# A change to a kernel

A Trainium2 kernel in raw Bass. Each change is traced through the code before it is run; then its result is given, and at the end why.

## The inputs

From the reference program:

~~~python
kernel_name = 'mk_early_fusion_d1_tok_img768_r4_188ae3'
~~~

The reference program's inputs, by name, type and shape:

~~~text
x: float32 [8, 3, 112, 112]
txt: float32 [8, 128, 192]
L0_tok_W: float32 [768, 192]
L0_tok_b: float32 [192]
L0_tok_positions: float32 [1, 192, 14, 14]
L0_tok_cls_embedding: float32 [1, 1, 192]
L0_attn_e: float32 [2, 512, 192]
L0_attn_p: float32 [2, 512, 192]
L0_attn_ln_w: float32 [192]
L0_attn_W_qk: float32 [12, 192]
L0_attn_W_o: float32 [192, 2304]
L0_attn_wte: float32 [50257, 192]
L0_ffn_gate_w: float32 [192, 16]
L0_ffn_gate_b: float32 [16]
L0_ffn_bias: float32 [16]
L0_ffn_Wu: float32 [16, 192, 128]
L0_ffn_bu: float32 [16, 128]
L0_ffn_Wg: float32 [16, 192, 128]
L0_ffn_bg: float32 [16, 128]
L0_ffn_Wd: float32 [16, 128, 192]
L0_ffn_bd: float32 [16, 192]
L0_ffn_sWu: float32 [192, 128]
L0_ffn_sbu: float32 [128]
L0_ffn_sWg: float32 [192, 128]
L0_ffn_sbg: float32 [128]
L0_ffn_sWd: float32 [128, 192]
L0_ffn_sbd: float32 [192]
~~~

## The kernel

This version passes the check below. Parts that the changes do not touch are left out, as marked.

~~~python
from contextlib import ExitStack
import numpy as np
import concourse.bass as bass
from concourse import mybir
F32 = mybir.dt.float32
F32R = mybir.dt.float32r
BF16 = mybir.dt.bfloat16
ALU = mybir.AluOpType
ACT = mybir.ActivationFunctionType
AX = mybir.AxisListType
P = 128
EPS = 1e-5
MASKED = -1e30
NEVER = -3e38
class Tally:
    def __init__(self, sem):
        self.sem, self.base, self.n = sem, 0, 0
    @property
    def at(self):
        return self.base + self.n
    def mark(self, ins):
        ins.then_inc(self.sem, 1)
        self.n += 1
    def restart(self, base):
        self.base, self.n = base, 0
def early_fusion_kernel(nc, x, txt, tok_W, tok_b, tok_pos, tok_cls, ln_w, W_qk, W_o, wte,
                        gate_w, gate_b, bias, Wu, bu, Wg, bg, Wd, bd, sWu, sbu, sWg, sbg, sWd, sbd, out):
    PAIRS, _, KX, _ = x.shape
    B = 2 * PAIRS
    NTXT, _, E = txt.shape
    NPOS = 49
    NIMG = 1 + NPOS
    S = NIMG + NTXT
    TAIL = S - P
    NH = W_qk.shape[1] // 2
    EB = E - P
    V = wte.shape[0]
    NE = Wu.shape[0]
    HID = Wu.shape[2]
    GRP = 4
    UPB = NH // GRP
    UPP = 2 * UPB
    SP = P + 64
    CW = 2 * S
    TT = 2 * TAIL
    COLS = [(0, P), (CW - P, P), (P, TT)]
    NCH = NH * E // P
    SCALE = float(E) ** -0.5
    WARM = 16
    WROWS = V // P
    WR = 14
    NCHUNK = WROWS // WR
    WREST = V - P * WROWS
    assert TAIL <= 64 and EB == 64 and HID == P and WROWS == WR * NCHUNK and NH == GRP * UPB
    assert PAIRS == 4 and KX == 6 and NPOS <= 64
    NT = 3 * PAIRS
    TG = NE // 2
    TOPK = 4
    ROUTE = 2.5
    NW = NE + 1
    with ExitStack() as ctx:
        def sb(name, shape, dt=F32):
            return ctx.enter_context(nc.sbuf_tensor(name, shape, dt))
        def sem(name):
            return ctx.enter_context(nc.semaphore(name))
        bank = [ctx.enter_context(nc.psum_tensor(f"bank{n}", [P, 512], F32)) for n in range(8)]
# ... lines 67 to 77 left out
        upper = sb("upper", [P, 1])
        sign = sb("sign", [P, 1])
        wtok = sb("wtok", [P, KX, E])
        postab = sb("postab", [P, E])
        tokb = sb("tokb", [P, E])
        area_a = sb("area_a", [P, 2 * NH * SP])
        area_b = sb("area_b", [P, 2 * NH * SP])
        def part_of(area, at, *shape):
            n = 1
            for d in shape[1:]:
                n *= d
            names = "abcd"[:len(shape) - 1]
            dims = {c: d for c, d in zip(names, shape[1:])}
            return area[0:shape[0], at:at + n].rearrange(f"p ({' '.join(names)}) -> p {' '.join(names)}", **dims)
        woT = sb("woT", [P, NCH, E])
        w2 = sb("w2", [P, 2, NH])
        w2a, w2b = w2[:, 0], w2[0:64, 1]
        lnw = sb("lnw", [P, E])
        gwa = sb("gwa", [P, NE])
# ... lines 97 to 102 left out
        R = sb("R", [P, NT, E])
        z = sb("z", [P, 2, 2, E])
        st = sb("st", [P, 4, 6])
        mv = sb("mv", [P, 4, 2])
        pause = sb("pause", [P, 1])
        ve = sb("ve", [P, 4])
        rs = sb("rs", [P, 4])
        xn = sb("xn", [P, 2, 2, E])
        xa = sb("xa", [P, 2, SP])
        xb = sb("xb", [P, 2, SP])
        qa = part_of(area_a, 0, P, 2, 3, NH, 64)
        qb = part_of(area_b, 0, P, 2, 3, NH, 64)
        nmax = sb("nmax", [P, 2, 6])
        psums = sb("psums", [P, 2, 6])
        rsum = sb("rsum", [P, 6])
        pm = sb("pm", [P, 2, GRP, P])
        pt = sb("pt", [P, 2, 2, S])
        pT0 = sb("pT0", [P, GRP, S])
        pT1 = sb("pT1", [P, GRP, TAIL])
        oT = sb("oT", [P, NCH, CW])
        ximg = oT[:].rearrange("p c t -> p (c t)")[:, 0:PAIRS * KX * P].rearrange("p (i k t) -> p i k t", i=PAIRS, k=KX)
# ... lines 124 to 126 left out
        cbc = sb("cbc", [P, E])
        fa = part_of(area_a, 0, P, PAIRS, CW)
        fb = part_of(area_a, PAIRS * CW, P, PAIRS, CW)
        xf = hin[:].rearrange("p b c e -> p (b c e)").rearrange("p (i t e) -> p i t e", i=PAIRS, t=3)
        lg = sb("lg", [P, NT, NE])
# ... lines 132 to 139 left out
        PAD = 8
# ... lines 141 to 152 left out
        with nc.sbuf_tensor("wacc", [P, 2, WR, E], F32) as wacc:
# ... lines 154 to 174 left out
        s_w2 = sem("s_w2")
        s_pad = sem("s_pad")
        var_ready = sem("var_ready")
        rstd_ready = sem("rstd_ready")
        z_ready = sem("z_ready")
        xn_ready = sem("xn_ready")
        xnT_psum = sem("xnT_psum")
        xnT_ready = sem("xnT_ready")
        qa_ready = sem("qa_ready")
        qb_ready = sem("qb_ready")
        scores_main = sem("scores_main")
        scores_tail = sem("scores_tail")
        max_main = sem("max_main")
        max_tail = sem("max_tail")
        exp_main = sem("exp_main")
        exp_tail = sem("exp_tail")
        prob_main = sem("prob_main")
# ... lines 192 to 237 left out
        WLOADS = 6
        DLOADS = 3
        block = ctx.enter_context(nc.Block())
        @block.sync
        def _(sp):
            TM = P - NIMG
            def text_in(n, b0, b1):
                sp.dma_start(hin[NIMG:P, b0:b1, 0, :], txt[0:TM, b0:b1, :]).then_inc(s_text[n], 16)
                sp.dma_start(hin[0:TAIL, b0:b1, 1, :], txt[TM:NTXT, b0:b1, :]).then_inc(s_text[n], 16)
# ... lines 247 to 264 left out
            def load_in(slot, up, gt):
                for c, w in enumerate((up, gt)):
                    sp.dma_start(wra[:, slot, c, :], w[0:P, :]).then_inc(w_in[slot], 16)
                    sp.dma_start(wrb[0:64, slot, c, :], w[P:E, :]).then_inc(w_in[slot], 16)
                    sp.dma_start(wrb[64:P, slot, c, :], w[P:E, :]).then_inc(w_in[slot], 16)
            def load_down(slot, dn, b1, b2):
                sp.dma_start(wdn[:, slot, :], dn).then_inc(wd_in[slot], 16)
                sp.dma_start(bcol[:, slot, 0:1], b1).then_inc(wd_in[slot], 16)
                sp.dma_start(bcol[:, slot, 1:2], b2).then_inc(wd_in[slot], 16)
            def routed_in(slot, e):
                load_in(slot, Wu[bass.ds(e, 1)].rearrange("a k h -> (a k) h"),
                        Wg[bass.ds(e, 1)].rearrange("a k h -> (a k) h"))
            def routed_down(slot, e):
                load_down(slot, Wd[bass.ds(e, 1)].rearrange("a k h -> (a k) h"),
                          bu[bass.ds(e, 1)].rearrange("a h -> h a"), bg[bass.ds(e, 1)].rearrange("a h -> h a"))
            def split_done(k):
                sp.wait_ge(wal_ready, k + 1)
                sp.wait_ge(wbs_ready, k + 1)
# ... lines 283 to 306 left out
        def _(pool):
# ... lines 308 to 349 left out
            own.mark(pool.tensor_copy(nregf[:], nregi[:]))
            pool.wait_ge(pool_own, own.at)
            own.mark(pool.tensor_tensor(nregf[:], nregf[:], shift[:], ALU.add))
            pool.wait_ge(pool_own, own.at)
            pool.memset(wts[:], 1.0).then_inc(s_const, 1)
            pool.wait_ge(s_const, 1)
            pool.memset(qb[64:P], 0.0).then_inc(s_pad, 1)
            pool.wait_ge(s_pad, 3)
            def rstd(n, count):
                pool.wait_ge(var_ready, count)
                pool.tensor_tensor(rs[:, 0:n], ve[:, 0:n], mhalf[:, 0:n], ALU.pow).then_inc(rstd_ready, 1)
            def add_rows(c):
                side = c % 2
                if c >= 2:
                    pool.wait_ge(wte_in[side], 16 * (c // 2))
                    pool.dma_start(wacc[:, side], wte_v[c], accum_op=ALU.add,
                                   max_dma_last_dim=4 * WR * E // 2).then_inc(wte_in[side], 16)
                else:
                    pool.dma_start(wacc[:, side], wte_v[c]).then_inc(wte_in[side], 16)
# ... lines 369 to 386 left out
            def x_lows(i):
                pool.wait_ge(xfT_act, 2 * i + 2)
                pool.tensor_tensor(xal[:, i], fa[:, i], xah[:, i].bitcast(F32), ALU.subtract).then_inc(x_low, 1)
                pool.wait_ge(xfT_dve, 2 * i + 2)
                pool.tensor_tensor(xbl[:, i], fb[:, i], xbh[:, i].bitcast(F32), ALU.subtract).then_inc(x_low, 1)
            for i in range(PAIRS - 1):
                rstd(3, PAIRS + i + 1)
            x_lows(0)
            x_lows(1)
            def w_low(slot, k):
                pool.wait_ge(wh_ready, 2 * k + 1)
                pool.tensor_tensor(wal[:, slot], wra[:, slot], wah[:, slot].bitcast(F32),
                                   ALU.subtract).then_inc(wal_ready, 1)
            w_low(0, 0)
            rstd(3, 2 * PAIRS)
            x_lows(2)
            x_lows(3)
            w_low(1, 1)
            with pool.Fori(0, NE // 2 - 1) as j:
                w_low(0, 2 * j + 2)
                w_low(1, 2 * j + 3)
            w_low(0, NE)
        @block.scalar
        def _(act):
            act.dma_start(wtok[:], tok_W).then_inc(s_tokw, 16)
            act.dma_start(w2[:], W_qk.rearrange("p (c h) -> p c h", c=2)).then_inc(s_small, 16)
            act.dma_start(postab[:], tok_pos).then_inc(s_pos, 16)
            act.dma_start(tokb[:], tok_b.rearrange("(a e) -> a e", a=1).broadcast_to([P, E])).then_inc(s_pos, 16)
            act.dma_start(lnw[:], ln_w.rearrange("(a e) -> a e", a=1).broadcast_to([P, E])).then_inc(s_small, 16)
            def turn_out(b, bt):
                act.wait_ge(xnT_psum, bt + 1)
                act.activation(xa[:, b, :], bank[7][:, 0:SP], ACT.Copy).then_inc(xnT_ready, 1)
                act.activation(xb[0:64, b, :], bank[7][0:64, SP:2 * SP], ACT.Copy).then_inc(xnT_ready, 1)
            def exps(u, U):
                sl = u % 2
                act.wait_ge(max_main, U + 1)
                for j in range(GRP):
                    last = act.activation(pm[:, sl, j, :], bank[0][:, j * P:(j + 1) * P], ACT.Exp,
                                          bias=nmax[:, sl, j:j + 1], accum_out=psums[:, sl, j:j + 1])
                last.then_inc(exp_main, 1)
                act.wait_ge(max_tail, U + 1)
                for k in range(2):
                    last = act.activation(pt[:, sl, k, :], bank[1][:, k * S:(k + 1) * S], ACT.Exp,
                                          bias=nmax[:, sl, 4 + k:5 + k], accum_out=psums[:, sl, 4 + k:5 + k])
                last.then_inc(exp_tail, 1)
            def prob_out(u, U):
                act.wait_ge(turned_main, U + 1)
                at = 0 if u < UPB else TAIL
                act.activation(pT0[:, :, at:at + P], bank[2][:, :].rearrange("p (j t) -> p j t", j=GRP),
                               ACT.Copy).then_inc(probT_main, 1)
            def mix_out(u, U):
                g, b = u % UPB, u // UPB
                act.wait_ge(pv_done, 3 * U + 1)
                act.activation(oT[:, 6 * g:6 * g + 2, b * S:(b + 1) * S],
                               bank[4][:, 0:2 * S].rearrange("p (j t) -> p j t", j=2), ACT.Copy).then_inc(ot_act, 1)
            def queries_b(b, bt, groups):
                for g in groups:
                    for h in range(GRP * g, GRP * g + GRP):
                        last = act.activation(qb[0:64, b, :, h, :], xb[0:64, b, :].rearrange("p (c t) -> p c t", c=3),
                                              ACT.Copy, scale=w2b[:, h:h + 1])
                    last.then_inc(qb_ready, 1)
            turn_out(0, 0)
            act.wait_ge(xnT_ready, 2)
            act.wait_ge(s_w2, 1)
            queries_b(0, 0, [0])
            turn_out(1, 1)
            queries_b(0, 0, [1])
            exps(0, 0)
            queries_b(0, 0, [2])
            act.wait_ge(xnT_ready, 4)
            queries_b(1, 1, range(UPB))
            def pair(i, last):
                U = UPP * i
                for u in range(UPP - 1):
                    exps(u + 1, U + u + 1)
                    if u >= 1:
                        mix_out(u - 1, U + u - 1)
                    if u == 3 and not last:
                        turn_out(0, 2 * i + 2)
                    prob_out(u, U + u)
                    if u == 4 and not last:
                        act.wait_ge(xnT_ready, 4 * i + 6)
                        queries_b(0, 2 * i + 2, [0, 1])
                mix_out(4, U + 4)
                if not last:
                    turn_out(1, 2 * i + 3)
                prob_out(5, U + 5)
                if not last:
                    exps(0, U + 6)
                mix_out(5, U + 5)
                if not last:
                    act.wait_ge(xnT_ready, 4 * i + 8)
                    queries_b(0, 2 * i + 2, [2])
                    queries_b(1, 2 * i + 3, range(UPB))
            with act.Fori(0, PAIRS - 1) as i:
                pair(i, False)
            pair(PAIRS - 1, True)
            act.wait_ge(avg_psum, 1)
            def features_act(i):
                act.wait_ge(xfT_psum, i + 1)
                act.activation(fa[:, i, :], bank[i % 2][:, 0:CW], ACT.Copy).then_inc(xfT_act, 1)
                act.activation(xah[:, i, :], bank[i % 2][:, 0:CW], ACT.Copy).then_inc(xfT_act, 1)
            def silu(st_, n):
                sl = n % 2
                act.wait_ge(up_ready, st_ + 1)
                if n >= 2:
                    act.wait_ge(hid_ready, st_ - 1)
                act.activation(sil[:, sl, :], bank[sl][:, 0:CW], ACT.Silu,
                               bias=bcol[:, (n // PAIRS) % 2, 0:1]).then_inc(silu_ready, 1)
            features_act(0)
            features_act(1)
            act.wait_ge(w_in[0], 16 * WLOADS)
            act.activation(wah[:, 0], wra[:, 0], ACT.Copy).then_inc(wh_ready, 1)
            act.activation(wbt[:], wrb[:, 0], ACT.Copy, scale=sign[:, 0:1]).then_inc(wh_ready, 1)
            features_act(2)
            act.wait_ge(wd_in[0], 16 * DLOADS)
# ... lines 503 to 506 left out
            def w_high(slot, loads):
                act.wait_ge(w_in[slot], 16 * WLOADS * loads)
                act.activation(wah[:, slot], wra[:, slot], ACT.Copy).then_inc(wh_ready, 1)
                act.activation(wbt[:], wrb[:, slot], ACT.Copy, scale=sign[:, 0:1]).then_inc(wh_ready, 1)
            for n in range(1, PAIRS):
                if n == 2:
                    w_high(1, 1)
                silu(n, n)
            def two_silus(j, last):
                for m in range(2 * PAIRS):
                    if m == 2:
                        w_high(0, j + 2)
                    if m == PAIRS + 2 and not last:
                        w_high(1, j + 2)
                    if m == 0:
                        act.wait_ge(wd_in[1], 16 * DLOADS * (j + 1))
                    if m == PAIRS:
                        act.wait_ge(wd_in[0], 16 * DLOADS * (j + 2))
                    silu(2 * PAIRS * j + PAIRS + m, PAIRS + m)
# ... lines 526 to 528 left out
            for q in range(NT // 4):
                act.wait_ge(wT_psum, q + 1)
                act.activation(wT[:, 4 * q:4 * q + 4, :], wT_bank[q][0:NW, :].rearrange("p (t r) -> p t r", t=4),
                               ACT.Copy).then_inc(wT_ready, 1)
            for i in range(PAIRS):
                act.wait_ge(bias_added, (3 * i + 2) // 2 + 1)
# ... lines 535 to 539 left out
        def _(pe):
            pe.wait_ge(s_const, 1)
            for _ in range(WARM):
                pe.matmul(bank[0][:, :], identb[:], cmask[:].rearrange("p (a t) -> p a t", a=1).broadcast_to([P, GRP, P]),
                          start=True, stop=True)
            def embed(i):
                pe.wait_ge(s_x[i], 16)
                for k in range(KX):
                    last = pe.matmul(emb_bank[i][:, 0:E], ximg[:, i, k, :], wtok[:, k, :], start=(k == 0), stop=(k == KX - 1))
                last.then_inc(s_embps, 1)
            pe.wait_ge(s_tokw, 16)
            embed(0)
            embed(1)
            def turn_in(b, bt, i):
                pe.wait_ge(z_ready, 2 * i + b + 1)
                if not isinstance(bt, int) or bt:
                    pe.wait_ge(xnT_ready, 2 * bt)
                pe.transpose(bank[7][:, 0:P], z[:, b, 0, 0:P], ident[:])
                pe.transpose(bank[7][:, P:SP], z[0:64, b, 1, 0:P], ident[0:64, 0:64])
                pe.transpose(bank[7][0:64, SP:SP + P], z[:, b, 0, P:E], ident[:])
                pe.transpose(bank[7][0:64, SP + P:2 * SP], z[0:64, b, 1, P:E], ident[0:64, 0:64]).then_inc(xnT_psum, 1)
            def scores(u, U):
                g, b = u % UPB, u // UPB
                h = GRP * g
                main = bank[0][:, :].rearrange("p (j t) -> p j t", j=GRP)
                if not isinstance(U, int) or U:
                    pe.wait_ge(exp_main, U)
                split = bank[0][:, :].rearrange("p (j c t) -> p j c t", j=GRP, c=2)
                pe.matmul(split, xa[:, b, 0:P], qa[:, b, 0:2, h:h + GRP, :].rearrange("p c j t -> p j c t"),
                          start=True, stop=False)
                pe.matmul(split, xb[:, b, 0:P], qb[:, b, 0:2, h:h + GRP, :].rearrange("p c j t -> p j c t"),
                          start=False, stop=False)
                pe.matmul(main, identb[:], cmask[:].rearrange("p (a t) -> p a t", a=1).broadcast_to([P, GRP, P]),
                          start=False, stop=True).then_inc(scores_main, 1)
                if not isinstance(U, int) or U:
                    pe.wait_ge(exp_tail, U)
                for k in range(2):
                    o = bank[1][:, k * S:(k + 1) * S]
                    pair_a = qa[:, b, 2, h + 2 * k:h + 2 * k + 2, :].rearrange("p j t -> p (j t)")
                    pair_b = qb[:, b, 2, h + 2 * k:h + 2 * k + 2, :].rearrange("p j t -> p (j t)")
                    pe.matmul(o, pair_a, xa[:, b, 0:S], start=(k == 0), stop=False, skip_group_check=True)
                    pe.matmul(o, pair_b, xb[:, b, 0:S], start=False, stop=(k == 1), skip_group_check=True)
                o = bank[1][:, 0:2 * S].rearrange("p (j t) -> p j t", j=2)[:, :, P:S]
                pe.matmul(o, identb[:], tmask[:, 0:TAIL].rearrange("p (a t) -> p a t", a=1).broadcast_to([P, 2, TAIL]),
                          start=False, stop=True, skip_group_check=True).then_inc(scores_tail, 1)
            def queries_in(bt, g):
                pe.wait_ge(qa_ready, UPB * bt + g + 1)
                pe.wait_ge(qb_ready, UPB * bt + g + 1)
            def turn_probs(u, U):
                sl = u % 2
                pe.wait_ge(prob_main, U + 1)
                for j in range(GRP):
                    last = pe.transpose(bank[2][:, j * P:(j + 1) * P], pm[:, sl, j, :], ident[:])
                last.then_inc(turned_main, 1)
                pe.wait_ge(prob_tail, U + 1)
                for k in range(2):
                    pe.transpose(bank[3][:, k * P:(k + 1) * P], pt[:, sl, k, 0:P], ident[:])
                    last = pe.transpose(bank[3][0:TAIL, (2 + k) * P:(3 + k) * P], pt[:, sl, k, P:S], ident[:])
                last.then_inc(turned_tail, 1)
            def mix(u, U, i):
                b = u // UPB
                tl = slice(P, S) if b == 0 else slice(0, TAIL)
                pe.wait_ge(probT_main, U + 1)
# ... lines 603 to 608 left out
                for q in range(2):
# ... lines 610 to 616 left out
                    pe.matmul(o[:, :, tl], xn[:, b, 1, 0:P], pT1[:, 2 * q:2 * q + 2, :], start=False,
                              stop=True, skip_group_check=True).then_inc(pv_done, 1)
                halves = [bank[6][64 * jj:64 * jj + 64, 0:2 * S].rearrange("p (q t) -> p q t", q=2) for jj in range(2)]
                for jj, o in enumerate(halves):
# ... lines 621 to 625 left out
            def turn_ffn(i):
                pe.wait_ge(xf_ready, i + 1)
                if i >= 2:
                    pe.wait_ge(xfT_act, 2 * (i - 1))
                    pe.wait_ge(xfT_dve, 2 * (i - 1))
                for t, (at, n) in enumerate(COLS):
                    pe.transpose(bank[i % 2][:, at:at + n], xf[0:n, i, t, 0:P], ident[0:n, 0:n])
                    last = pe.transpose(bank[2 + i % 2][:, at:at + n], xf[0:n, i, t, P:2 * P], ident[0:n, 0:n])
                last.then_inc(xfT_psum, 1)
            def gate(i):
                pe.wait_ge(xfT_act, 2 * i + 1)
                pe.wait_ge(xfT_dve, 2 * i + 1)
                if i >= 1:
                    pe.wait_ge(gate_ready, i)
                for t, (at, n) in enumerate(COLS):
                    o = bank[6][0:n, t * NE:(t + 1) * NE]
                    pe.matmul(o, fa[:, i, at:at + n], gwa[:], start=True, stop=False)
                    last = pe.matmul(o, fb[0:64, i, at:at + n], gwb[:], start=False, stop=True)
                last.then_inc(gate_psum, 1)
            def project(U, between=()):
                pe.wait_ge(ot_act, U + UPP)
                pe.wait_ge(ot_dve, 2 * (U + UPB))
                for t, (at, n) in enumerate(COLS):
                    if t == 1:
# ... lines 650 to 653 left out
                    if t >= 1:
                        last.then_inc(wo_done, 1)
                    for step, k in between[t] if between else ():
                        step(k)
            turn_in(0, 0, 0)
            turn_in(1, 1, 0)
            pe.wait_ge(s_pad, 3)
            queries_in(0, 0)
            scores(0, 0)
            embed(2)
            embed(3)
            def mean():
                pe.wait_ge(wsum_ready, 1)
                pe.wait_ge(wte_rest, 16)
                pe.wait_ge(xnT_ready, 2 * B)
                parts = [wacc[:, 0, r, :] for r in range(4)] + [wrest[:]]
                for o, at, m in ((bank[7][:, 0:1], 0, P), (bank[7][0:64, 1:2], P, 64), (bank[7][64:P, 1:2], P, 64)):
                    for k, part in enumerate(parts):
                        last = pe.matmul(o, part[:, at:at + m], vmean[:], start=(k == 0), stop=(k == len(parts) - 1))
                last.then_inc(avg_psum, 1)
            def mean_projected():
                pe.wait_ge(avg_ready, 1)
                pe.wait_ge(wbar_ready, 1)
                for c in range(3):
                    last = pe.matmul(bank[7][:, E:2 * E], avg[:, c // 2:c // 2 + 1].broadcast_to([P, P]), wbar[:, c, :],
                                     start=(c == 0), stop=(c == 2))
                last.then_inc(c_psum, 1)
            def pair(i, last):
                U = UPP * i
                for u in range(UPP - 1):
                    queries_in(2 * i + (u + 1) // UPB, (u + 1) % UPB)
                    scores(u + 1, U + u + 1)
                    if u >= 1:
                        mix(u - 1, U + u - 1, i)
                    if u == 3 and not last:
                        turn_in(0, 2 * i + 2, i + 1)
                    if u == 4 and last:
                        mean()
                    turn_probs(u, U + u)
                mix(4, U + 4, i)
                if last:
                    mean_projected()
                if not last:
                    turn_in(1, 2 * i + 3, i + 1)
                turn_probs(5, U + 5)
                if not last:
                    queries_in(2 * i + 2, 0)
                    scores(0, U + 6)
                mix(5, U + 5, i)
                if last:
                    pe.wait_ge(s_small2, 96)
                    project(U, (((turn_ffn, 0),), ((turn_ffn, 1), (gate, 0), (turn_ffn, 2)), ((gate, 1),)))
                else:
                    project(U)
# ... lines 708 to 712 left out
            def products(dst, c, i, k):
                o = dst[:, 0:CW]
                pe.matmul(o, wah[:, k, c], xah[:, i], start=True, stop=False)
                pe.matmul(o, wah[:, k, c], xal[:, i], start=False, stop=False)
                pe.matmul(o, wal[:, k, c], xah[:, i], start=False, stop=False)
                pe.matmul(o, wbs[:, k, c], xbh[:, i], start=False, stop=False)
                return pe.matmul(o, wbs[:, k, c], xbl[:, i], start=False, stop=True)
            def expert_in(k, loads, slot):
                pe.wait_ge(w_in[slot], 16 * WLOADS * loads)
                pe.wait_ge(wd_in[slot], 16 * DLOADS * loads)
                pe.wait_ge(wh_ready, 2 * k + 2)
                pe.wait_ge(wal_ready, k + 1)
                pe.wait_ge(wbs_ready, k + 1)
            def up_gate(n, st_, k):
                sl = n % 2
                if n >= 2:
                    pe.wait_ge(silu_ready, st_ - 1)
                products(bank[sl], 0, n % PAIRS, k).then_inc(up_ready, 1)
                if n >= 2:
                    pe.wait_ge(hid_ready, st_ - 1)
                products(bank[2 + sl], 1, n % PAIRS, k).then_inc(gt_ready, 1)
            def down(n, st_, k):
                sl = n % 2
                pe.wait_ge(hid_ready, st_ + 1)
                for t, (at, rows) in enumerate(COLS):
                    if n >= 2 and t != 1:
                        pe.wait_ge(acc_done, 2 * (st_ - 1) - (1 if t == 0 else 0))
                    o = bank[4 + sl][:, t * E:(t + 1) * E] if t < 2 else bank[6 + sl][0:TT, 0:E]
                    last = pe.matmul(o, hidT[:, sl, at:at + rows], wdn[:, k, :], start=True, stop=True)
                    if t >= 1:
                        last.then_inc(down_done, 1)
# ... lines 744 to 782 left out
            for r in range(NT // 2):
                pe.wait_ge(wT_ready, min(NT // 4, max(r, 1)))
                for t in (2 * r, 2 * r + 1):
                    last = pe.matmul(bias_bank[r][:, (t % 2) * E:(t % 2 + 1) * E], wT[:, t, :], bdx[:], start=True,
                                     stop=True)
                last.then_inc(bias_psum, 1)
        @block.vector
        def _(dve):
            own = Tally(dve_own)
            def link(ins):
                own.mark(ins)
                dve.wait_ge(dve_own, own.at)
            dve.memset(hin[:, :, 1, :], 0.0).then_inc(s_zero, 1)
            own.mark(dve.memset(lg[:], 0.0))
            own.mark(dve.memset(scan[:], 0.0))
            own.mark(dve.memset(mv[:], 1.0))
            dve.memset(xb[64:P], 0.0).then_inc(s_pad, 1)
            dve.memset(pT1[:], 0.0).then_inc(s_pad, 1)
            own.mark(dve.memset(R[:, 2::3, :], 0.0))
            dve.wait_ge(s_const, 1)
            own.mark(dve.reciprocal(nreg[:], nregf[:]))
            dve.wait_ge(dve_own, own.at)
            own.mark(dve.tensor_scalar(nnreg[:], nreg[:], -1.0, None, ALU.mult))
            dve.wait_ge(s_small, 32)
            dve.scalar_tensor_tensor(out=w2[:], in0=w2[:], scalar=SCALE, in1=w2[:], op0=ALU.mult,
                                     op1=ALU.mult).then_inc(s_w2, 1)
            dve.wait_ge(s_w2, 1)
            link(dve.tensor_scalar(lnw[:], lnw[:], (1.0 + EPS) ** -0.5, None, ALU.mult))
            dve.wait_ge(s_pos, 32)
            link(dve.tensor_tensor(postab[:], postab[:], tokb[:], ALU.add))
            def embeds_out(i):
                dve.wait_ge(s_embps, i + 1)
                for half in range(2):
                    rows = slice(64 * half, 64 * half + NPOS)
                    last = dve.tensor_tensor(hin[0:NPOS, 2 * i + half, 0, :], emb_bank[i][rows, 0:E], postab[rows, :], ALU.add)
                last.then_inc(s_hin, 1)
            def stats_begin(tiles, add):
                n = len(tiles)
                for t, src in enumerate(tiles):
                    own.mark(dve.bn_stats(st[0:src.shape[0], t, :], src))
                dve.wait_ge(dve_own, own.at)
                dve.memset(pause[:], 0.0)
                for t, src in enumerate(tiles):
                    own.mark(dve.bn_aggr(mv[0:src.shape[0], t, :], st[0:src.shape[0], t, :]))
                dve.wait_ge(dve_own, own.at)
                dve.tensor_scalar(ve[:, 0:n], mv[:, 0:n, 1], add, None, ALU.add).then_inc(var_ready, 1)
            def norm_begin(h):
                stats_begin([h[:, 0, 0, :], h[:, 0, 1, :], h[:, 1, 0, :], h[:, 1, 1, :]], EPS * EPS / (1.0 + EPS))
            def norm_end(i, h):
                dve.wait_ge(rstd_ready, i + 1)
                for b in range(2):
                    for t in range(2):
                        own.mark(dve.tensor_scalar(z[:, b, t, :], h[:, b, t, :], mv[:, 2 * b + t, 0:1],
                                                   rs[:, 2 * b + t:2 * b + t + 1], ALU.subtract, ALU.mult))
                    dve.wait_ge(dve_own, own.at)
                    dve.tensor_tensor(z[:, b], z[:, b], lnw[:].rearrange("p (a e) -> p a e", a=1)
                                      .broadcast_to([P, 2, E]), ALU.mult).then_inc(z_ready, 1)
            def keep(b, i):
                dve.wait_ge(z_ready, 2 * i + b + 1)
                dve.tensor_copy(xn[:, b], z[:, b]).then_inc(xn_ready, 1)
            def queries(b, bt, groups=range(UPB)):
                dve.wait_ge(xnT_ready, 2 * bt + 2)
                for h in range(GRP * groups[0], GRP * (groups[-1] + 1)):
                    last = dve.tensor_scalar(qa[:, b, :, h, :], xa[:, b, :].rearrange("p (c t) -> p c t", c=3),
                                             w2a[:, h:h + 1], None, ALU.mult)
                    if h % GRP == GRP - 1:
                        last.then_inc(qa_ready, 1)
            def maxima(u, U):
                sl = u % 2
                dve.wait_ge(scores_main, U + 1)
                dve.tensor_reduce(nmax[:, sl, 0:GRP], bank[0][:, :].rearrange("p (j t) -> p j t", j=GRP), AX.X,
                                  ALU.max, negate=True).then_inc(max_main, 1)
                dve.wait_ge(scores_tail, U + 1)
                dve.tensor_reduce(nmax[:, sl, GRP:GRP + 2], bank[1][:, 0:2 * S].rearrange("p (j t) -> p j t", j=2),
                                  AX.X, ALU.max, negate=True).then_inc(max_tail, 1)
            def divide(u, U):
                sl = u % 2
                dve.wait_ge(exp_main, U + 1)
                dve.wait_ge(exp_tail, U + 1)
                link(dve.reciprocal(rsum[:], psums[:, sl, :]))
                dve.tensor_tensor(pm[:, sl], pm[:, sl],
                                  rsum[:, 0:GRP].rearrange("p (j a) -> p j a", a=1).broadcast_to([P, GRP, P]),
                                  ALU.mult).then_inc(prob_main, 1)
                dve.tensor_tensor(pt[:, sl], pt[:, sl],
                                  rsum[:, GRP:GRP + 2].rearrange("p (j a) -> p j a", a=1).broadcast_to([P, 2, S]),
                                  ALU.mult).then_inc(prob_tail, 1)
            def tails_out(u, U):
                at = P if u < UPB else 0
                dve.wait_ge(turned_tail, U + 1)
                dve.tensor_copy(pT0[:, :, at:at + TAIL], bank[3][:, 0:2 * P].rearrange("p (j t) -> p j t", j=GRP)
                                [:, :, 0:TAIL]).then_inc(probT_tail, 1)
                dve.tensor_copy(pT1[0:TAIL, :, :], bank[3][0:TAIL, 2 * P:4 * P].rearrange("p (j t) -> p j t", j=GRP)
                                [:, :, 0:TAIL]).then_inc(probT_tail, 1)
            def mix_out(u, U):
                g, b = u % UPB, u // UPB
                dve.wait_ge(pv_done, 3 * U + 2)
                dve.tensor_copy(oT[:, 6 * g + 3:6 * g + 5, b * S:(b + 1) * S],
                                bank[5][:, 0:2 * S].rearrange("p (j t) -> p j t", j=2)).then_inc(ot_dve, 1)
                dve.wait_ge(pv_done, 3 * U + 3)
                dve.tensor_copy(oT[:, 6 * g + 2:6 * g + 6:3, b * S:(b + 1) * S],
                                bank[6][:, 0:2 * S].rearrange("p (q t) -> p q t", q=2)).then_inc(ot_dve, 1)
            def residual(i):
                for t in range(3):
                    dve.wait_ge(wo_done, 2 * i + (1 if t < 2 else 2))
                    n, m = COLS[t][1], t // 2
                    src = bank[4][:, t * E:(t + 1) * E] if t < 2 else bank[5][0:n, 0:E]
                    old = hin[:, 2 * i + t, 0, :] if t < 2 else htail[0:n, i, :]
                    dve.scalar_tensor_tensor(out=R[0:n, 3 * i + t, :], in0=src, scalar=nreg[0:n, m:m + 1], in1=old,
                                             op0=ALU.mult, op1=ALU.add).then_inc(proj_read, 1)
            def logits(i):
                dve.wait_ge(gate_psum, i + 1)
                dve.tensor_tensor(lg[:, 3 * i:3 * i + 2, :], bank[6][:, 0:2 * NE].rearrange("p (t e) -> p t e", t=2),
                                  gbb[:].rearrange("p (a e) -> p a e", a=1).broadcast_to([P, 2, NE]), ALU.add)
                dve.tensor_tensor(lg[0:TT, 3 * i + 2, :], bank[6][0:TT, 2 * NE:3 * NE], gbb[0:TT, :],
                                  ALU.add).then_inc(gate_ready, 1)
            def tiles_of(i):
                return [R[0:COLS[t][1], 3 * i + t, :] for t in range(3)]
            def correct(i):
                dve.wait_ge(proj_read, 3 * (PAIRS if i == PAIRS - 1 else PAIRS - 1))
                tiles = tiles_of(i)
                for t in range(3):
                    n, m = COLS[t][1], t // 2
                    own.mark(dve.scalar_tensor_tensor(out=tiles[t], in0=cbc[0:n, :], scalar=nnreg[0:n, m:m + 1],
                                                      in1=tiles[t], op0=ALU.mult, op1=ALU.add))
                dve.wait_ge(dve_own, own.at)
                stats_begin(tiles, EPS)
            def experts_in(i):
                dve.wait_ge(rstd_ready, PAIRS + i + 1)
                tiles = tiles_of(i)
                for t in range(3):
                    n = COLS[t][1]
                    dve.tensor_scalar(xf[0:n, i, t, 0:E], tiles[t], mv[0:n, t, 0:1], rs[0:n, t:t + 1],
                                      ALU.subtract, ALU.mult)
                    last = dve.tensor_scalar(xf[0:n, i, t, E:2 * P], tiles[t][:, P:E], mv[0:n, t, 0:1],
                                             rs[0:n, t:t + 1], ALU.subtract, ALU.mult)
                last.then_inc(xf_ready, 1)
            def w_stack(slot, k):
                dve.wait_ge(wh_ready, 2 * k + 2)
                dve.scalar_tensor_tensor(out=wbs[:, slot], in0=wrb[:, slot], scalar=upper[:, 0:1],
                                         in1=wbt[:].bitcast(F32), op0=ALU.mult, op1=ALU.add).then_inc(wbs_ready, 1)
            def fuse(n, st_):
                sl = n % 2
                dve.wait_ge(gt_ready, st_ + 1)
                dve.wait_ge(silu_ready, st_ + 1)
                if n >= 2:
                    dve.wait_ge(down_done, 2 * (st_ - 1))
                dve.scalar_tensor_tensor(out=hidT[:, sl, 0:CW], in0=bank[2 + sl][:, 0:CW],
                                         scalar=bcol[:, (n // PAIRS) % 2, 1:2], in1=sil[:, sl, :], op0=ALU.add,
                                         op1=ALU.mult).then_inc(hid_ready, 1)
            def features_out(i):
                dve.wait_ge(xfT_psum, i + 1)
                dve.tensor_copy(fb[:, i, :], bank[2 + i % 2][:, 0:CW]).then_inc(xfT_dve, 1)
                dve.tensor_copy(xbh[:, i, :], bank[2 + i % 2][:, 0:CW]).then_inc(xfT_dve, 1)
            embeds_out(0)
            dve.wait_ge(s_text[0], 48)
            dve.wait_ge(s_hin, 1)
            norm_begin(hin[:, 0:2])
            embeds_out(1)
            norm_end(0, hin[:, 0:2])
            queries(0, 0)
            keep(0, 0)
            keep(1, 0)
            dve.wait_ge(s_text[1], 64)
            dve.wait_ge(s_hin, 2)
            norm_begin(hin[:, 2:4])
            maxima(0, 0)
            embeds_out(2)
            embeds_out(3)
            queries(1, 1)
            def pair(i, last, norms):
                U = UPP * i
                for u in range(UPP - 1):
                    divide(u, U + u)
                    maxima(u + 1, U + u + 1)
                    if u >= 1:
                        mix_out(u - 1, U + u - 1)
# ... lines 959 to 977 left out
                            dve.tensor_copy(avg[:], bank[7][:, 0:2]).then_inc(avg_ready, 1)
                    if not last:
                        if u == 1:
                            norm_end(i + 1, hin[:, 2 * i + 2:2 * i + 4] if isinstance(i, int) else hin[:, bass.ds(2 * i + 2, 2)])
                        if u == 3:
                            keep(0, i + 1)
                            queries(0, 2 * i + 2, [0])
                        if u == 4:
                            queries(0, 2 * i + 2, [1, 2])
                divide(5, U + 5)
                mix_out(4, U + 4)
                tails_out(5, U + 5)
                if last:
                    dve.wait_ge(c_psum, 1)
                    link(dve.tensor_copy(cbc[:], bank[7][:, E:2 * E]))
                    correct(0)
                if not last:
                    maxima(0, U + 6)
                mix_out(5, U + 5)
                if not last:
                    keep(1, i + 1)
                    queries(1, 2 * i + 3)
                    if norms:
                        norm_begin(hin[:, bass.ds(2 * i + 4, 2)])
                else:
                    experts_in(0)
                    correct(1)
                    experts_in(1)
                    features_out(0)
# ... lines 1007 to 1014 left out
            per = UPP + (4 + 4) + 4
            with dve.Fori(0, PAIRS - 2) as i:
                own.restart(per * i + start)
                pair(i, False, True)
# ... lines 1019 to 1030 left out
            def rows(v, n):
                return v.rearrange("p (t a) -> p t a", a=1).broadcast_to([P, NT, n])
            def softmax_start():
                dve.wait_ge(gate_ready, PAIRS)
                link(dve.tensor_reduce(mx[:], lg[:], AX.X, ALU.max))
                dve.tensor_tensor(lg[:], lg[:], rows(mx[:], NE), ALU.subtract).then_inc(nmx_ready, 1)
            def softmax_end():
                dve.wait_ge(gexp, 1)
                link(dve.tensor_reduce(mx[:], sc[:], AX.X, ALU.add))
                link(dve.reciprocal(mx[:], mx[:]))
                link(dve.tensor_tensor(sc[:], sc[:], rows(mx[:], NE), ALU.mult))
                link(dve.tensor_tensor(sel[:], sc[:],
                                       rbias[:].rearrange("p (a e) -> p a e", a=1).broadcast_to([P, NT, NE]), ALU.add))
                link(dve.tensor_reduce(gs[:], sel[:].rearrange("p t (g a) -> p t g a", a=2), AX.X, ALU.add))
# ... lines 1045 to 1065 left out
            def choose_groups():
                first_four(gs, TG)
                pairs = above[:, :, 0:TG].rearrange("p t (g a) -> p t g a", a=1).broadcast_to([P, NT, TG, 2])
                link(dve.tensor_tensor(sel[:].rearrange("p t (g a) -> p t g a", a=2),
                                       sel[:].rearrange("p t (g a) -> p t g a", a=2), pairs, ALU.mult))
                link(dve.tensor_scalar(gs[:], above[:, :, 0:TG], -1.0, -NEVER, ALU.add, ALU.mult))
                pairs = gs[:].rearrange("p t (g a) -> p t g a", a=1).broadcast_to([P, NT, TG, 2])
                link(dve.tensor_tensor(sel[:].rearrange("p t (g a) -> p t g a", a=2),
                                       sel[:].rearrange("p t (g a) -> p t g a", a=2), pairs, ALU.add))
            def choose_experts():
                first_four(sel, NE)
                dve.scalar_tensor_tensor(out=wts[:, :, 0:NE], in0=above[:], scalar=ROUTE, in1=sc[:], op0=ALU.mult,
                                         op1=ALU.mult).then_inc(wts_ready, 1)
            def gather(n, st_, e):
                sl, i = n % 2, n % PAIRS
# ... lines 1081 to 1130 left out
_INS = ['x', 'txt', 'L0_tok_W', 'L0_tok_b', 'L0_tok_positions', 'L0_tok_cls_embedding', 'L0_attn_ln_w', 'L0_attn_W_qk',
# ... lines 1132 to 1134 left out
_OUTS = [((8, 178, 192), 'float32')]
def _patches(x):
    b, c, h, w = x.shape
    g = h // 16
    t = x.reshape(b, c, g, 16, g, 16).transpose(0, 2, 4, 1, 3, 5).reshape(b // 2, 2, g * g, c * 2, P)
    out = np.zeros((b // 2, P, c * 2, 2, 64), x.dtype)
    out[..., 0:g * g] = t.transpose(0, 4, 3, 1, 2)
    return out.reshape(b // 2, P, c * 2, P)
def _positions(pos):
    e, h = pos.shape[1:3]
    t = pos[0, :, 0::2, 0::2].reshape(e, -1).T
    out = np.zeros((2, 64, e), pos.dtype)
    out[:, 0:t.shape[0]] = t
    return out.reshape(P, e)
def _head_scales(w):
    out = np.zeros((P, 2, w.shape[0]), w.dtype)
    out[:, 0] = w[:, 0:P].T
    out[0:64, 1] = w[:, P:].T
    return out.reshape(P, -1)
def _head_rows(w):
    e = w.shape[0]
    t = w.T.reshape(-1, 2, e, e)
    low = t[:, :, P:].reshape(-1, 1, P, e)
    return np.concatenate([t[:, :, 0:P], low], axis=1).reshape(-1, P, e).transpose(1, 0, 2)
_LAID = {'x': _patches, 'txt': lambda t: t.transpose(1, 0, 2), 'L0_tok_W': lambda w: w.reshape(-1, P, w.shape[1]).transpose(1, 0, 2),
         'L0_tok_positions': _positions, 'L0_attn_W_qk': _head_scales, 'L0_attn_W_o': _head_rows}
def kernel(**inputs):
# ... lines 1162 to 1167 left out
    for name in _INS:
        a = _np.ascontiguousarray(_LAID[name](_np.asarray(inputs[name])) if name in _LAID else inputs[name])
        arrays[f"in_{name}_dram"] = a
        args.append(nc.dram_tensor(f"in_{name}_dram", a.shape, _mybir.dt.from_np(a.dtype), kind="ExternalInput").ap())
    for i, (shape, dtype) in enumerate(_OUTS):
        dt = _mybir.dt.from_np(_np.dtype(dtype))
        args.append(nc.dram_tensor(f"out_{i}_dram", shape, dt, kind="ExternalOutput").ap())
# ... lines 1175 to 1178 left out
~~~

## The check

Each version is built for the chip and then run in the instruction-level simulator with its race detector on. The run must end, and the outputs must be finite and agree with the reference within bounds. A version can fail by a data race, a semaphore race, a deadlock, NaN or inf, wrong values, a read of memory that it has not written, or a refusal by the build. The simulator fills memory that was never written with NaN and refuses most reads of bytes that still belong to an earlier tile. The race detector takes semaphore waits and drains, with what follows from them, as order. Queue order serves between TensorE's matmuls and transposes, except in the row-tile case below; on another engine it does not order a compute instruction's write after an earlier compute instruction's read, whatever the distance. It also counts as data races, when nothing orders them, two engines on one PSUM bank and 32-partition quadrant, reads included; two matmuls from different row tiles of one tiling mode into one bank and quadrant; and two Pool instructions in which different Q7 cores both read or both write the same 16 partitions, the cores being counted from each operand's start partition. A wait on an engine's compute instruction covers its earlier compute instructions. Most reads of SBUF or PSUM bytes last written under another tensor's name are refused, padding included.

## Change 1, to the kernel above

~~~diff
--- before.py
+++ after.py
@@ -81,7 +81,9 @@
         postab = sb("postab", [P, E])
         tokb = sb("tokb", [P, E])
         area_a = sb("area_a", [P, 2 * NH * SP])
-        area_b = sb("area_b", [P, 2 * NH * SP])
+        with nc.sbuf_tensor("area_b", [P, 2 * NH * SP], F32) as area_b:
+            pass
+        round_b = sb("round_b", [P, 2 * NH * SP], F32R)
         def part_of(area, at, *shape):
             n = 1
             for d in shape[1:]:
@@ -109,9 +111,11 @@
         rs = sb("rs", [P, 4])
         xn = sb("xn", [P, 2, 2, E])
         xa = sb("xa", [P, 2, SP])
-        xb = sb("xb", [P, 2, SP])
+        xb = sb("xb", [64, 2, SP])
+        xbu = sb("xbu", [P, 2, SP], F32R)
+        xbv = sb("xbv", [P, 2, SP], F32R)
         qa = part_of(area_a, 0, P, 2, 3, NH, 64)
-        qb = part_of(area_b, 0, P, 2, 3, NH, 64)
+        qb = part_of(round_b, 0, P, 2, 3, NH, 64)
         nmax = sb("nmax", [P, 2, 6])
         psums = sb("psums", [P, 2, 6])
         rsum = sb("rsum", [P, 6])
@@ -181,7 +185,10 @@
         xnT_psum = sem("xnT_psum")
         xnT_ready = sem("xnT_ready")
         qa_ready = sem("qa_ready")
+        qb_high = sem("qb_high")
         qb_ready = sem("qb_ready")
+        xb_low = sem("xb_low")
+        xb_high = sem("xb_high")
         scores_main = sem("scores_main")
         scores_tail = sem("scores_tail")
         max_main = sem("max_main")
@@ -353,8 +360,6 @@
             pool.wait_ge(pool_own, own.at)
             pool.memset(wts[:], 1.0).then_inc(s_const, 1)
             pool.wait_ge(s_const, 1)
-            pool.memset(qb[64:P], 0.0).then_inc(s_pad, 1)
-            pool.wait_ge(s_pad, 3)
             def rstd(n, count):
                 pool.wait_ge(var_ready, count)
                 pool.tensor_tensor(rs[:, 0:n], ve[:, 0:n], mhalf[:, 0:n], ALU.pow).then_inc(rstd_ready, 1)
@@ -416,6 +421,8 @@
             def turn_out(b, bt):
                 act.wait_ge(xnT_psum, bt + 1)
                 act.activation(xa[:, b, :], bank[7][:, 0:SP], ACT.Copy).then_inc(xnT_ready, 1)
+                act.activation(xbu[0:64, b, :], bank[7][0:64, SP:2 * SP], ACT.Copy)
+                act.activation(xbu[64:P, b, :], bank[7][0:64, SP:2 * SP], ACT.Copy).then_inc(xb_high, 1)
                 act.activation(xb[0:64, b, :], bank[7][0:64, SP:2 * SP], ACT.Copy).then_inc(xnT_ready, 1)
             def exps(u, U):
                 sl = u % 2
@@ -444,7 +451,7 @@
                     for h in range(GRP * g, GRP * g + GRP):
                         last = act.activation(qb[0:64, b, :, h, :], xb[0:64, b, :].rearrange("p (c t) -> p c t", c=3),
                                               ACT.Copy, scale=w2b[:, h:h + 1])
-                    last.then_inc(qb_ready, 1)
+                    last.then_inc(qb_high, 1)
             turn_out(0, 0)
             act.wait_ge(xnT_ready, 2)
             act.wait_ge(s_w2, 1)
@@ -464,9 +471,11 @@
                     if u == 3 and not last:
                         turn_out(0, 2 * i + 2)
                     prob_out(u, U + u)
+                    if u == 3 and not last:
+                        act.wait_ge(xnT_ready, 4 * i + 6)
+                        queries_b(0, 2 * i + 2, [0])
                     if u == 4 and not last:
-                        act.wait_ge(xnT_ready, 4 * i + 6)
-                        queries_b(0, 2 * i + 2, [0, 1])
+                        queries_b(0, 2 * i + 2, [1])
                 mix_out(4, U + 4)
                 if not last:
                     turn_out(1, 2 * i + 3)
@@ -554,6 +563,7 @@
                 pe.wait_ge(z_ready, 2 * i + b + 1)
                 if not isinstance(bt, int) or bt:
                     pe.wait_ge(xnT_ready, 2 * bt)
+                    pe.wait_ge(xb_low, bt)
                 pe.transpose(bank[7][:, 0:P], z[:, b, 0, 0:P], ident[:])
                 pe.transpose(bank[7][:, P:SP], z[0:64, b, 1, 0:P], ident[0:64, 0:64])
                 pe.transpose(bank[7][0:64, SP:SP + P], z[:, b, 0, P:E], ident[:])
@@ -567,8 +577,9 @@
                 split = bank[0][:, :].rearrange("p (j c t) -> p j c t", j=GRP, c=2)
                 pe.matmul(split, xa[:, b, 0:P], qa[:, b, 0:2, h:h + GRP, :].rearrange("p c j t -> p j c t"),
                           start=True, stop=False)
-                pe.matmul(split, xb[:, b, 0:P], qb[:, b, 0:2, h:h + GRP, :].rearrange("p c j t -> p j c t"),
-                          start=False, stop=False)
+                for x_ in (xbu, xbv):
+                    pe.matmul(split, x_[:, b, 0:P], qb[:, b, 0:2, h:h + GRP, :].rearrange("p c j t -> p j c t"),
+                              start=False, stop=False)
                 pe.matmul(main, identb[:], cmask[:].rearrange("p (a t) -> p a t", a=1).broadcast_to([P, GRP, P]),
                           start=False, stop=True).then_inc(scores_main, 1)
                 if not isinstance(U, int) or U:
@@ -578,13 +589,16 @@
                     pair_a = qa[:, b, 2, h + 2 * k:h + 2 * k + 2, :].rearrange("p j t -> p (j t)")
                     pair_b = qb[:, b, 2, h + 2 * k:h + 2 * k + 2, :].rearrange("p j t -> p (j t)")
                     pe.matmul(o, pair_a, xa[:, b, 0:S], start=(k == 0), stop=False, skip_group_check=True)
-                    pe.matmul(o, pair_b, xb[:, b, 0:S], start=False, stop=(k == 1), skip_group_check=True)
+                    pe.matmul(o, pair_b, xbu[:, b, 0:S], start=False, stop=False, skip_group_check=True)
+                    pe.matmul(o, pair_b, xbv[:, b, 0:S], start=False, stop=(k == 1), skip_group_check=True)
                 o = bank[1][:, 0:2 * S].rearrange("p (j t) -> p j t", j=2)[:, :, P:S]
                 pe.matmul(o, identb[:], tmask[:, 0:TAIL].rearrange("p (a t) -> p a t", a=1).broadcast_to([P, 2, TAIL]),
                           start=False, stop=True, skip_group_check=True).then_inc(scores_tail, 1)
             def queries_in(bt, g):
                 pe.wait_ge(qa_ready, UPB * bt + g + 1)
                 pe.wait_ge(qb_ready, UPB * bt + g + 1)
+                if g == 0:
+                    pe.wait_ge(xb_low, bt + 1)
             def turn_probs(u, U):
                 sl = u % 2
                 pe.wait_ge(prob_main, U + 1)
@@ -657,7 +671,7 @@
                         step(k)
             turn_in(0, 0, 0)
             turn_in(1, 1, 0)
-            pe.wait_ge(s_pad, 3)
+            pe.wait_ge(s_pad, 1)
             queries_in(0, 0)
             scores(0, 0)
             embed(2)
@@ -796,7 +810,6 @@
             own.mark(dve.memset(lg[:], 0.0))
             own.mark(dve.memset(scan[:], 0.0))
             own.mark(dve.memset(mv[:], 1.0))
-            dve.memset(xb[64:P], 0.0).then_inc(s_pad, 1)
             dve.memset(pT1[:], 0.0).then_inc(s_pad, 1)
             own.mark(dve.memset(R[:, 2::3, :], 0.0))
             dve.wait_ge(s_const, 1)
@@ -847,6 +860,21 @@
                                              w2a[:, h:h + 1], None, ALU.mult)
                     if h % GRP == GRP - 1:
                         last.then_inc(qa_ready, 1)
+            def split_low(b, bt):
+                dve.wait_ge(xb_high, bt + 1)
+                for at in (0, 64):
+                    last = dve.tensor_tensor(xbv[at:at + 64, b, :], bank[7][0:64, SP:2 * SP], xbu[0:64, b, :].bitcast(F32),
+                                             ALU.subtract)
+                last.then_inc(xb_low, 1)
+            def query_lows(b, bt, groups):
+                dve.wait_ge(xnT_ready, 2 * bt + 2)
+                for g in groups:
+                    dve.wait_ge(qb_high, UPB * bt + g + 1)
+                    for h in range(GRP * g, GRP * g + GRP):
+                        last = dve.scalar_tensor_tensor(out=qb[64:P, b, :, h, :], in0=xb[0:64, b, :].rearrange(
+                            "p (c t) -> p c t", c=3), scalar=w2b[:, h:h + 1], in1=qb[0:64, b, :, h, :].bitcast(F32),
+                            op0=ALU.mult, op1=ALU.subtract)
+                    last.then_inc(qb_ready, 1)
             def maxima(u, U):
                 sl = u % 2
                 dve.wait_ge(scores_main, U + 1)
@@ -939,16 +967,23 @@
             norm_begin(hin[:, 0:2])
             embeds_out(1)
             norm_end(0, hin[:, 0:2])
-            queries(0, 0)
+            split_low(0, 0)
+            queries(0, 0, [0])
+            query_lows(0, 0, [0])
+            queries(0, 0, [1, 2])
             keep(0, 0)
             keep(1, 0)
+            split_low(1, 1)
+            query_lows(0, 0, [1])
             dve.wait_ge(s_text[1], 64)
             dve.wait_ge(s_hin, 2)
             norm_begin(hin[:, 2:4])
             maxima(0, 0)
             embeds_out(2)
             embeds_out(3)
+            query_lows(0, 0, [2])
             queries(1, 1)
+            query_lows(1, 1, range(UPB))
             def pair(i, last, norms):
                 U = UPP * i
                 for u in range(UPP - 1):
@@ -981,8 +1016,10 @@
                             norm_end(i + 1, hin[:, 2 * i + 2:2 * i + 4] if isinstance(i, int) else hin[:, bass.ds(2 * i + 2, 2)])
                         if u == 3:
                             keep(0, i + 1)
+                            split_low(0, 2 * i + 2)
                             queries(0, 2 * i + 2, [0])
                         if u == 4:
+                            query_lows(0, 2 * i + 2, [0])
                             queries(0, 2 * i + 2, [1, 2])
                 divide(5, U + 5)
                 mix_out(4, U + 4)
@@ -995,8 +1032,12 @@
                     maxima(0, U + 6)
                 mix_out(5, U + 5)
                 if not last:
+                    query_lows(0, 2 * i + 2, [1])
                     keep(1, i + 1)
+                    split_low(1, 2 * i + 3)
+                    query_lows(0, 2 * i + 2, [2])
                     queries(1, 2 * i + 3)
+                    query_lows(1, 2 * i + 3, range(UPB))
                     if norms:
                         norm_begin(hin[:, bass.ds(2 * i + 4, 2)])
                 else:
~~~

### Trace

1. The diff, in order.
- `area_b` becomes a scoped tensor that closes at once. `round_b`, F32R and of the same shape, follows it.
- `xb` shrinks to 64 partitions. `xbu` and `xbv` ([P, 2, SP], F32R) are new, and `qb` views `round_b`.
- Semaphores `qb_high`, `xb_low`, `xb_high` are added.
- Pool loses the `qb[64:P]` memset and `wait_ge(s_pad, 3)`.
- ACT `turn_out`: two activations from bank 7 into `xbu`, the second incrementing `xb_high`, placed before the `xb` activation.
- `queries_b` increments `qb_high`, and group 0 moves to u == 3.
- PE `turn_in` also waits for `xb_low`. `scores` uses `xbu` and `xbv`, and `queries_in` waits for `xb_low` at g == 0. The `s_pad` wait drops to 1.
- DVE loses the `xb[64:P]` memset and gains `split_low` and `query_lows`, called in the prologue and in `pair`.

2. Storage. Can `round_b` be read under the wrong name? Its low half is written by ACT `qb[0:64, ...]` and its high half by DVE `qb[64:P, ...]`. Both write under `round_b` before PE reads it. Other users of `area_b` fall in omitted lines, so nothing is claimed of them. Growth is 2 x 2 x 192 x 4 = 3072 bytes per partition, and the total cannot be formed from the printed lines.

3. Arithmetic. Let x be xb, xh its rounded form in both halves of `xbu`, and xl = x - xh in both halves of `xbv`. `query_lows` computes (xb * w) - qh, so `qb` holds qh below and ql above. The two matmuls give xh(qh+ql) + xl(qh+ql), which is x times q over 64 features. All 128 contraction rows are now written, so the zero padding is no longer needed. The values agree.

4. Operand legality. `split_low` reads one PSUM input (`bank[7][0:64, ...]`) and one SBUF input. The Trainium skill allows a VectorE instruction at most one tensor input from PSUM, so this is legal. In `query_lows`, `xb[0:64]`, `qb[0:64]` and `w2b` all start at partition 0, so no differing SBUF quadrants arise. The output starts at 64 with 64 partitions. Each new matmul pairs F32R with F32R.

5. `s_pad`. Which increments remain? Only `dve.memset(pT1[:], 0.0).then_inc(s_pad, 1)` among the printed lines. PE waits for 1 and Pool no longer waits. Nothing printed starves.

6. Prologue progress. ACT `turn_out(0, 0)` raises `xb_high` to 1 and `xnT_ready` to 2. DVE `split_low(0, 0)` needs `xb_high` 1 and gives `xb_low` 1. PE `turn_in(1, 1, 0)` needs `xnT_ready` 2 and `xb_low` 1. ACT `queries_b(0, 0, [0])` gives `qb_high` 1, and DVE then gives `qb_ready` 1. PE `queries_in(0, 0)` needs `qa_ready` 1, `qb_ready` 1 and `xb_low` 1. DVE `split_low(1, 1)` needs `xb_high` 2 from `turn_out(1, 1)`, which waits only on PE. `query_lows(0, 0, [1])` needs `qb_high` 2, issued before `exps(0, 0)`. `query_lows(0, 0, [2])` needs 3, issued after `exps(0, 0)`; DVE has already run `maxima(0, 0)`. No cycle.

7. Steady trip i = 1. `turn_in(0, 4, 2)` needs `xb_low` 4, supplied by the `split_low(1, 3)` that ended trip 0. `split_low(0, 4)` at u == 3 needs `xb_high` 5, from `turn_out(0, 4)` at ACT u == 3, ahead of `prob_out`. `turn_in(1, 5, 2)` needs `xb_low` 5, which that split gives. `query_lows(0, 4, [0])` at u == 4 needs `qb_high` 13, and ACT issues it at u == 3. Group 1 needs 14, issued at u == 4; group 2 needs 15, after `exps(0, U + 6)`, whose maximum DVE has already issued. The last pair skips all of it. Every count can be met.

8. Reuse of `xbu`, `xbv` and `qb`. Could a b = 0 write overtake unit 2's scores? ACT has passed `max_main` and `max_tail` for unit 4 through `exps(4)` when it reaches `turn_out(0, ...)`, and DVE has passed `scores_tail` for unit 4. Both cover PE's earlier reads. For b = 1, `turn_out(1, ...)` follows `exps(5)`, which likewise covers unit 5's scores. These reuses are ordered.

9. Bank 7 inside `turn_out`. The new sequence on ACT is
`act.activation(xbu[64:P, b, :], bank[7][0:64, SP:2 * SP], ACT.Copy).then_inc(xb_high, 1)`
then
`act.activation(xb[0:64, b, :], bank[7][0:64, SP:2 * SP], ACT.Copy).then_inc(xnT_ready, 1)`.
DVE begins with `dve.wait_ge(xb_high, bt + 1)` and reads `bank[7][0:64, SP:2 * SP]` twice. Is the second ACT read ordered against those DVE reads? The `xb_high` increment covers the `xbu` activations and what precedes them, not the `xb` activation behind them.

10. Does another wait supply the missing order for `split_low(0, 0)`? Before it, DVE has run `norm_end(0, ...)`, which waits for `rstd_ready`, long before bank 7 is filled. Previously the first DVE wait here was `xnT_ready` 2 in `queries(0, 0)`; now `queries(0, 0, [0])` comes after the split. In the other direction, ACT does not wait for `xb_low` before reading into `xb`. So ACT and DVE may read bank 7, quadrants 0 and 1, together. The Trainium skill's PSUM page says ScalarE reading with VectorE reading on one bank and quadrant collides, reads included, and measures the error for it. The check counts the same thing as a data race.

11. Other instances. `split_low(1, 1)` waits for `xb_high` 2, while the `xb` activation of `turn_out(1, 1)` gives `xnT_ready` 4; DVE has seen at most 2. `split_low(0, 2 * i + 2)` and `split_low(1, 2 * i + 3)` have the same shape. PE overwriting bank 7 is guarded by both `xnT_ready` and `xb_low`, so that side is closed.

12. Weighing. Progress, arithmetic and reuse hold on the printed lines, while omitted `area_b` uses and total space remain unseen. The bank 7 pair is unordered from the first `turn_out`, whatever the schedule, and a detector working from waits should report it there. The forecast is a data race, as a PSUM bank conflict between ACT's `xb` copy and DVE's `split_low`.

Verdict before the run: it fails with a data race (chance of passing: 4 in 100).

### Result

The version failed with a data race.

~~~text
PsumBankConflict: PSUM bank conflict (core 0): DVE READ(bank7) and the earlier Activation READ(bank7) both use PSUM bank 7, partitions 0-31, and nothing orders them: the earlier instruction is Activation instruction #9 and engine DVE is only synchronized with Activation instructions through #8.
Prior Instruction I-378 : ACT Activation out=[dt.float32@xb_set:[[384, 64], [1, 192]]] in=[dt.float32@bank7_set+192:[[512, 64], [1, 192]], 0, 1, 0] func=ActivationFunctionType.Copy  update:S[xnT_ready]++1
Current Instruction I-2171 : DVE TensorTensor wait:S[xb_high]>=1 out=[dt.float32r@xbv_set:[[384, 64], [1, 192]]] in=[dt.float32@bank7_set+192:[[512, 64], [1, 192]], dt.float32@xbu_set:[[384, 64], [1, 192]]] op=AluOpType.subtract 
~~~

## Trying a fix

Steps 9 to 11 found it. Activation instruction #9 is the `xb` copy from bank 7; DVE's `wait:S[xb_high]>=1` reaches only #8, the second `xbu` copy. `xb_high` must follow all three reads of that range, so the `xb` copy has to come first, for every `turn_out`.

~~~diff
--- before.py
+++ after.py
@@ -422,7 +422,7 @@
                 act.wait_ge(xnT_psum, bt + 1)
                 act.activation(xa[:, b, :], bank[7][:, 0:SP], ACT.Copy).then_inc(xnT_ready, 1)
+                act.activation(xb[0:64, b, :], bank[7][0:64, SP:2 * SP], ACT.Copy).then_inc(xnT_ready, 1)
                 act.activation(xbu[0:64, b, :], bank[7][0:64, SP:2 * SP], ACT.Copy)
                 act.activation(xbu[64:P, b, :], bank[7][0:64, SP:2 * SP], ACT.Copy).then_inc(xb_high, 1)
-                act.activation(xb[0:64, b, :], bank[7][0:64, SP:2 * SP], ACT.Copy).then_inc(xnT_ready, 1)
             def exps(u, U):
                 sl = u % 2
~~~

`xb_high` now covers every ACT read of bank 7 in `turn_out`, so `split_low` starts after them. `xnT_ready` no longer covers the `xbu` copies, but `turn_in` and `queries_in` also wait for `xb_low`, which DVE raises after `xb_high`. `mean` follows such a wait too. All counts and the space total stay as they were. The remaining risk is a fault that the early stop hid, such as an `area_b` use in left-out lines. Chance of passing: 80 in 100.

The patched version passed the check.

The run confirms that the reorder cures the fault; the patched version was not run on a chip. It gives up only the release of `split_low` before the `xb` copy. Two phrases of the try go too far. "has to come first": waiting for `xnT_ready` at `2 * bt + 2` in `split_low` would also order the reads. "for every `turn_out`": `turn_out(1, 2 * i + 3)` was already ordered. No other printed place needs mending.

## Why change 1 failed

The deciding rule is in the check's text: two engines on one PSUM bank and 32-partition quadrant must be ordered, reads included. Before the change DVE took the turned values from SBUF, after a wait for `xnT_ready`, and did not read bank 7 at these places.

A chip would be harmed too wherever the reads overlap in time. The Trainium skill's PSUM page measured ScalarE read with VectorE read on one bank and quadrant as `PSUM_COLLISION` with wrong data. This kernel on a chip: not run.

The trace in hindsight. The forecast was right, and by the true cause. Steps 9 and 10 decided it.

Step 11 is false in part: it says `split_low(0, 2 * i + 2)` and `split_low(1, 2 * i + 3)` "have the same shape". The second is ordered. ACT runs `turn_out(1, 2 * i + 3)` before `prob_out(5, U + 5)`, PE's `mix(5, U + 5, i)` waits for `probT_main` U + 6, and DVE's `mix_out(5, U + 5)` waits for `pv_done` before that split. The first instance and `split_low(1, 1)` have no such printed chain.

The result settles the bank 7 doubt. Step 2's left-out `area_b` uses and space total gave no failure in the patched version, which keeps that storage.

To carry over. When a semaphore is raised partway through a run of PSUM reads to release another engine onto the same bank, check the instructions behind the increment, because reads on one bank and quadrant conflict too. Test each call site separately, since another semaphore chain may already order some of them.
